# A change to a kernel

A Trainium2 kernel in raw Bass. Each change is traced through the code before it is run; then its result is given, and at the end why.

## The inputs

From the reference program:

~~~python
kernel_name = 'mk_recurrent_d4_jaxref_r8_b26b24'
~~~

The reference program's inputs, by name, type and shape:

~~~text
L0_attn_x: float32 [8, 512, 128]
L0_attn_norm_w: float32 [128]
L0_attn_in_proj_w: float32 [128, 512]
L0_attn_conv_w: float32 [256, 4]
L0_attn_conv_b: float32 [256]
L0_attn_x_proj_w: float32 [256, 40]
L0_attn_dt_proj_w: float32 [8, 256]
L0_attn_dt_proj_b: float32 [256]
L0_attn_A_log: float32 [256, 16]
L0_attn_D: float32 [256]
L0_attn_out_proj_w: float32 [256, 128]
L0_ffn_Wqkv: float32 [6, 128, 3072]
L0_ffn_q_scale: float32 [6, 64]
L0_ffn_k_scale: float32 [6, 64]
L0_ffn_Wo: float32 [6, 1024, 128]
L0_ffn_ln_g: float32 [6, 128]
L0_ffn_ln_b: float32 [6, 128]
L0_ffn_W1: float32 [6, 128, 682]
L0_ffn_b1: float32 [6, 682]
L0_ffn_W2: float32 [6, 341, 128]
L0_ffn_b2: float32 [6, 128]
L1_attn_Wq: float32 [1024, 128]
L1_attn_Wk: float32 [1024, 128]
L1_attn_Wv: float32 [1024, 128]
L1_attn_Wlr: float32 [32, 128]
L1_attn_Wbeta: float32 [32, 128]
L1_attn_Wo: float32 [128, 1024]
L1_attn_W_in_init: float32 [1, 64, 16, 64]
L1_attn_W_out_init: float32 [1, 64, 16, 64]
L1_ffn_wqkv: float32 [2, 128, 1536]
L1_ffn_q_scale: float32 [2, 64]
L1_ffn_k_scale: float32 [2, 64]
L1_ffn_wo: float32 [2, 512, 128]
L1_ffn_ln_g: float32 [2, 128]
L1_ffn_ln_b: float32 [2, 128]
L1_ffn_w1: float32 [2, 128, 682]
L1_ffn_b1: float32 [2, 682]
L1_ffn_w2: float32 [2, 341, 128]
L1_ffn_b2: float32 [2, 128]
L2_attn_gamma: float32 [128]
L2_attn_beta: float32 [128]
L2_attn_W_in: float32 [128, 512]
L2_attn_conv_w: float32 [256, 4]
L2_attn_conv_b: float32 [256]
L2_attn_W_x: float32 [256, 40]
L2_attn_W_dt: float32 [8, 256]
L2_attn_b_dt: float32 [256]
L2_attn_A_log: float32 [256, 16]
L2_attn_D_skip: float32 [256]
L2_attn_W_out: float32 [256, 128]
L2_ffn_router_w: float32 [128, 64]
L2_ffn_gate_w: float32 [64, 128, 64]
L2_ffn_up_w: float32 [64, 128, 64]
L2_ffn_down_w: float32 [64, 64, 128]
L2_ffn_shared_gate_w: float32 [128, 64]
L2_ffn_shared_up_w: float32 [128, 64]
L2_ffn_shared_down_w: float32 [64, 128]
L3_attn_Wk: float32 [128, 128]
L3_attn_bk: float32 [128]
L3_attn_Wv: float32 [128, 128]
L3_attn_bv: float32 [128]
L3_attn_ln_g: float32 [128]
L3_attn_ln_b: float32 [128]
L3_attn_Wo: float32 [128, 128]
L3_attn_bo: float32 [128]
L3_ffn_Wr: float32 [128, 8]
L3_ffn_br: float32 [8]
L3_ffn_W_up: float32 [4, 128, 341]
L3_ffn_b_up: float32 [4, 341]
L3_ffn_W_down: float32 [8, 341, 128]
L3_ffn_b_down: float32 [8, 128]
~~~

## The kernel

This version passes the check below. Parts that the changes do not touch are left out, as marked.

~~~python
from contextlib import ExitStack, contextmanager
import numpy as np
import concourse.bass as bass
from concourse import mybir
F32 = mybir.dt.float32
BF16 = mybir.dt.bfloat16
I32 = mybir.dt.int32
ALU = mybir.AluOpType
ACT = mybir.ActivationFunctionType
AX = mybir.AxisListType
P = 128
C = 128
BATCH, SEQ = 8, 512
TT = SEQ // P
NT = BATCH * TT
EPS = 1e-5
DH = 64
QK_SCALE = 8.0
MASKED = -1e30
MOE_COPIES = 4
# ... lines 21 to 30 left out
    def __init__(self, sem, keys, past=None):
        self.sem, self.keys, self.past = sem, list(keys), past
# ... lines 33 to 35 left out
    def __call__(self, it, key, back=0):
        if self.past and (key not in self.index or self.per + self.index[key] < back):
# ... lines 38 to 46 left out
    def __init__(self, sem, name, tensors, keys, past=None):
# ... lines 48 to 57 left out
    def written(self, it, key, ago=0):
        s = self.full[self.where.get(key, 0)]
        return s(it, key, ago * s.per)
    def read(self, it, key, ago=0):
# ... lines 62 to 71 left out
    def all_read(self, it, keys, ago=0):
        return [self.read(it, k, ago) for k in self.last_in_banks(keys)]
    def all_written(self, it, keys, ago=0):
# ... lines 75 to 79 left out
class Room:
# ... lines 81 to 85 left out
    def sb(self, name, shape, dt=F32):
        return self.ctx.enter_context(self.nc.sbuf_tensor(f"{self.name}_{name}", shape, dt))
    def ps(self, name, shape, dt=F32):
        return self.ctx.enter_context(self.nc.psum_tensor(f"{self.name}_{name}", shape, dt))
# ... lines 90 to 93 left out
    def count(self, name, keys):
        s = Count(self.sem(name), keys, self.past)
        self.counts.append(s)
        return s
# ... lines 98 to 116 left out
def spread(ap, dim, n):
    shape = list(ap.shape)
    shape.insert(dim, n)
    return ap.unsqueeze(dim).broadcast_to(shape)
# ... lines 121 to 133 left out
def rotary_constants(window):
    f = np.float32
    half = np.arange(0, DH, 2).astype(f)
# ... lines 137 to 140 left out
    scale = np.power(base[None, :], ((t - f(SEQ // 2)) / f(window // 2))[:, None]).astype(f)
    cos, sin = np.cos(freqs).astype(f), np.sin(freqs).astype(f)
# ... lines 143 to 151 left out
    before = c >= i + P - window
# ... lines 153 to 158 left out
    key = np.arange(2 * window)[None, :]
# ... lines 160 to 183 left out
def lay_out_mamba(inputs, prefix, names):
# ... lines 185 to 187 left out
    shift = get["shift"].reshape(model, 1) if "shift" in get else np.zeros_like(gain)
    cols = np.concatenate([get["conv_w"], get["conv_b"][:, None], get["b_dt"][:, None], get["skip"][:, None]], 1)
# ... lines 190 to 206 left out
def lay_out_ttt(inputs):
    get = lambda n: np.asarray(inputs[f"L1_attn_{n}"])
    cont = np.ascontiguousarray
    H, N = 16, 64
    win, wout = get("W_in_init")[0], get("W_out_init")[0]
    pairs = lambda a: cont(a.reshape(N, H // 2, 2, N))
# ... lines 213 to 221 left out
def moe_constants():
    tokens, cap, pairs = BATCH * SEQ, 64, 32
# ... lines 224 to 226 left out
    copy = 2 * (np.arange(pairs) % (MOE_COPIES // 2))[None, :] + (np.arange(P) // cap)[:, None]
    slot[:, 1:] = copy * (tokens + TT * cap)
    return {"ramp": ramp.astype(np.float32), "slot": slot.astype(np.float32)}
def lay_out_moe(inputs):
    get = lambda n: np.asarray(inputs[f"L2_ffn_{n}"])
    cont = np.ascontiguousarray
    E, I = 64, 64
# ... lines 234 to 245 left out
def lay_out_quat(inputs):
# ... lines 247 to 249 left out
    rows = np.concatenate([by_comp(get("bk")), by_comp(get("bv")), get("bo")]).reshape(1, 3 * C)
# ... lines 251 to 254 left out
def narrow_attention_net(nc, g, name, heads, depth, w):
    inner = heads * DH
    n_chunks = inner // 512
    pairs = heads // 2
    GP = 4
    groups = pairs // GP
    W = 32
    NB = P // W
    KEYS = 2 * W
# ... lines 264 to 266 left out
    last_u = groups - 1
    def proj(tt, what, c):
        return ("proj", tt, what, c)
    def turn(tt, what, c):
        return ("turn", tt, what, c)
# ... lines 272 to 280 stand in the diff
    def tile_steps(tt):
        nxt, after, prev = (tt + 1) % TT, (tt + 2) % TT, (tt - 1) % TT
        side = [[s for s, at in SIDE if at == (tt, i)] for i in range(3)]
        steps = []
        for what, i in ORDER:
            if what == "side":
                steps += side[i]
            elif what == "v":
                steps += [proj(nxt, "v", i)]
            elif what in ("q", "k"):
                steps += [proj(after, what, i)]
            elif what in ("tq", "tk"):
# ... lines 293 to 300 stand in the diff
    MAIN = sum([tile_steps(tt) for tt in range(TT)], []) + [("end",)]
    QK_ORDER = [(what, c) for what, c in ORDER if what in ("q", "k")]
# ... lines 303 to 309 stand in the diff
            return -1
        if kind == "proj":
# ... lines 312 to 318 stand in the diff
        if step in FEED:
            return 1
        return 0
    def ago(step, other, sequences=0):
        n = lag(step) - lag(other) + sequences
        assert 0 <= n <= 1, (step, other, n)
# ... lines 325 to 331 stand in the diff
        at, places = 0.0, []
        for step in steps:
            at += TOOK[step[0]]
            for delay, made in events(step, D):
                places.append((at + delay if step[0] != "end" else 1e6, len(places), made))
        return [made for _, _, made in sorted(places)]
    def exps(tt, u):
        return [("exp", tt, u, i) for i in range(2 * GP)]
    def act_events(step, D):
        kind = step[0]
        if kind == "score":
# ... lines 343 to 349 stand in the diff
        if kind == "proj" and step[2] != "v":
            return [(D["copy"], step), (D["square"], ("square",) + step[1:])]
        if kind in ("shift", "gate", "end") or kind == "turn" or kind == "proj":
            return [(D["act_ring"], step)]
        return []
    def dve_events(step, D):
        kind = step[0]
        if kind == "proj" and step[2] != "v":
            found = [(D["rot"], ("rot",) + step[1:]), (D["ssq"], ("ssq",) + step[1:])]
            if step[2:] == QK_ORDER[-1]:
                found.append((D["newton"], ("newton", step[1])))
# ... lines 361 to 366 stand in the diff
    def pool_events(step, D):
        kind = step[0]
        if kind == "proj" and step[2] != "v":
            found = [(D["cos"], ("cos",) + step[1:]), (D["add"], ("add",) + step[1:])]
            if step[2:] == QK_ORDER[-1]:
                found += [(D["kmul"] + i, ("kmul", step[1], "k", i)) for i in range(n_chunks)]
            return found
        if kind in ("fetch", "layer", "end"):
            return [(0.0, step)]
        if kind == "fshift":
            return [(D["rstd"], ("rstd",))]
# ... lines 378 to 387 stand in the diff
        wqkv = r.sb("wqkv", [P, 3 * inner])
        wo = r.sb("wo", [P, pairs, C])
        w1 = r.sb("w1", [P, 2 * hid])
        w2 = r.sb("w2", [P, nhc, C])
# ... lines 392 to 397 left out
        mask = r.sb("mask", [P, 2, GP * KEYS], BF16)
        xb = r.sb("xb", [P, TT + 1, C])
        hT = r.sb("hT", [P, SEQ])
        PER_TILE = 2 * n_chunks
# ... lines 402 to 407 left out
        ssq = r.sb("ssq", [P, 2, PER_TILE, 8])
        est = r.sb("est", [P, PER_TILE, 8])
        rn = r.sb("rn", [P, TT, PER_TILE, 8])
        qT = r.sb("qT", [P, 2, pairs, P])
        kT = r.sb("kT", [P, pairs, W + SEQ])
        vb = r.sb("vb", [P, 2, 2, pairs, DH])
# ... lines 414 to 422 stand in the diff
        rstd = r.sb("rstd", [P, TT])
        shifted = r.sb("shifted", [P, TT])
        xn = r.sb("xn", [P, TT, C])
        hnT = r.sb("hnT", [P, SEQ])
        gate = r.sb("gate", [P, nhc, SEQ])
        hh = r.sb("hh", [P, nhc, SEQ])
# ... lines 429 to 440 stand in the diff
            ACT_STEPS, DVE_STEPS, POOL_STEPS = (in_order(STEPS, f) for f in (act_events, dve_events, pool_events))
            QK = [s for s in STEPS if s[0] == "proj" and s[2] != "v"]
            GROUPS = [s[1:] for s in STEPS if s[0] == "score"]
# ... lines 444 to 455 left out
            made_by = lambda steps, kind: [s[1:] for s in steps if s[0] == kind]
            xb_ready = r.count("xb_ready", [s for s in STEPS if s[0] == "fetch"])
            copied = r.count("copied", made_by(ACT_STEPS, "proj") and [s[1:] for s in QK])
            squared = r.count("squared", made_by(ACT_STEPS, "square"))
            summed = r.count("summed", made_by(DVE_STEPS, "ssq"))
            normed = r.count("normed", made_by(DVE_STEPS, "newton"))
            cosed = r.count("cosed", made_by(POOL_STEPS, "cos"))
            added = r.count("added", made_by(POOL_STEPS, "add"))
            scaled_k = r.count("scaled_k", made_by(POOL_STEPS, "kmul"))
# ... lines 465 to 475 stand in the diff
            xn_ready = r.count("xn_ready", fed)
            x2_ready = r.count("x2_ready", fed)
            FEED_DMAS = 5
# ... lines 479 to 482 left out
            def parity(key):
                return (key[0] * groups + key[1]) % 2
# ... lines 485 to 508 left out
            def _(e):
# ... lines 510 to 513 left out
                if STEPS is BEFORE:
                    e.dma_start(rope[:], w["rope"]).then_inc(loaded, 16)
                    e.dma_start(mask[:], w["mask"]).then_inc(loaded, 16)
# ... lines 517 to 522 left out
                def mix(it, tt):
# ... lines 524 to 532 left out
                    else:
                        e.wait_ge(*valued(it, (TT - 2, last_u), valued.per))
                    e.sem_inc(passed, 1)
                    for h in range(2):
                        at = h * DH
                        if tt:
                            e.dma_start(vmix[at:at + W, own, 0], vb[P - W:P, before, h]).then_inc(mixed[tt], 16)
                        e.dma_start(vmix[at + W:at + KEYS, own, 0], vb[0:W, own, h]).then_inc(mixed[tt], 16)
                        e.dma_start(vmix[at:at + KEYS, own, 1], vb[W:W + KEYS, own, h]).then_inc(mixed[tt], 16)
                        e.dma_start(vmix[at:at + KEYS, own, 2], vb[DH - at:DH - at + KEYS, own, h]).then_inc(mixed[tt], 16)
# ... lines 543 to 566 left out
                        e.wait_ge(*done)
                        e.sem_inc(passed, 1)
                    load_qkv(bass.ds((l + 1) % depth, 1))
            @block.gpsimd
# ... lines 571 to 577 stand in the diff
                    e.drain().then_inc(zeroed, 1)
                def body(e, it, b, l, last):
                    for step in POOL_STEPS:
                        kind = step[0]
                        if kind == "fetch":
                            e.wait_ge(*x2_ready(it, ("down",), x2_ready.per))
                            e.wait_ge(*ring.written(it, ("shift",), 1))
# ... lines 585 to 590 left out
                        elif kind == "cos":
# ... lines 592 to 594 left out
                            cos = table[:, 0 if what == "q" else 2, tt]
# ... lines 596 to 598 left out
                            e.tensor_tensor(rotated, qs[:, q % QN], spread(cos, 1, 8), ALU.mult).then_inc(cosed.sem, 1)
# ... lines 600 to 607 left out
                        elif kind == "kmul":
# ... lines 609 to 612 left out
                            e.tensor_tensor(rotated, rotated, spread(rn[:, tt, slot(step)], 2, DH), ALU.mult).then_inc(scaled_k.sem, 1)
# ... lines 614 to 624 left out
            def _(e):
                def body(e, it, b, l, last):
                    for step in ACT_STEPS:
                        kind = step[0]
                        if kind == "shift":
# ... lines 630 to 632 left out
                            e.activation(hT[:], ring.at(step)[:], ACT.Copy).then_inc(ring.empty_of(step), 1)
                        elif kind == "proj" and step[2] != "v":
# ... lines 635 to 637 left out
                            e.activation(qs[:, q % QN], ring.at(step)[:], ACT.Copy).then_inc(copied.sem, 1)
# ... lines 639 to 643 left out
                        elif kind == "proj":
# ... lines 645 to 649 left out
                            e.activation(vb[:, tt % 2, :, 4 * c:4 * c + 4, :].rearrange("p h j d -> p j h d"),
                                         ring.at(step).rearrange("p (j h d) -> p j h d", j=4, h=2),
                                         ACT.Copy).then_inc(ring.empty_of(step), 1)
                        elif kind == "turn":
                            _, tt, what, c = step
                            to = qT[:, tt % 2, 4 * c:4 * c + 4, :] if what == "q" else kT[:, 4 * c:4 * c + 4, W + tt * P:W + tt * P + P]
                            e.wait_ge(*ring.written(it, step))
                            e.activation(to, ring.at(step).rearrange("p (h d) -> p h d", h=4), ACT.Copy).then_inc(ring.empty_of(step), 1)
                        elif kind == "exp":
                            _, tt, u, i = step
                            key = (tt, u)
# ... lines 661 to 684 stand in the diff
                                a = e.activation(xn[:, tt], xn[:, tt], ACT.Identity, bias=shifted[:, tt:tt + 1],
                                                 scale=rstd[:, tt:tt + 1])
                            a.then_inc(xn_ready.sem, 1)
                        elif kind == "fturn":
                            e.wait_ge(*ring.written(it, ("up", nhc - 1), 1))
                            e.wait_ge(*ring.written(it, step))
                            e.activation(hnT[:], ring.at(step)[:], ACT.Identity, bias=ln[:, 1:2],
                                         scale=ln[:, 0:1]).then_inc(ring.empty_of(step), 1)
                        elif kind == "gate":
# ... lines 694 to 697 left out
                            e.activation(gate[0:n, c], ring.at(step)[0:n], ACT.Gelu,
                                         bias=b1[0:n, 1, c:c + 1]).then_inc(ring.empty_of(step), 1)
                        elif kind == "end":
                            e.wait_ge(feed_ready, (l + 1) * (16 * FEED_DMAS))
                            e.sem_inc(passed, 1)
                go_round(e, body)
# ... lines 704 to 710 stand in the diff
                        if kind == "layer" and last:
                            if l is None:
                                e.wait_ge(loaded, 48)
                            e.wait_ge(qkv_ready, 32 if l is None else (l + 1) * 32)
                            e.wait_ge(*cosed(it, (TT - 1,) + QK_ORDER[-1]))
                            for qk in range(2):
# ... lines 717 to 719 left out
                                e.scalar_tensor_tensor(table[:, 2 * qk], rope[:, 2 * qk], f, spread(sc, 1, TT),
                                                       ALU.mult, ALU.mult)
                                for o, i in ((0, h2), (h2, 0)):
                                    e.scalar_tensor_tensor(table[:, 2 * qk + 1, :, o:o + h2], rope[:, 2 * qk + 1, :, o:o + h2],
                                                           f, spread(sc[:, i:i + h2], 1, TT), ALU.mult, ALU.mult)
# ... lines 725 to 736 left out
                        elif kind == "ssq":
# ... lines 738 to 741 left out
                            e.tensor_reduce(ssq[:, tt % 2, slot(step)], sq[:, q % SN], AX.X, ALU.add).then_inc(summed.sem, 1)
                        elif kind == "newton":
                            tt = step[1]
                            flat = lambda t: t.rearrange("p c h -> p (c h)")
                            z, t, out = flat(ssq[:, tt % 2]), flat(est[:]), flat(rn[:, tt])
# ... lines 747 to 755 left out
                                e.drain()
                                a = e.scalar_tensor_tensor(out, t, 1.5, out, ALU.add, ALU.mult)
                            a.then_inc(normed.sem, 1)
                        elif kind == "max":
# ... lines 760 to 777 stand in the diff
                                e.wait_ge(*xb_ready(it, ("fetch",), 1))
                            e.wait_ge(*ring.written(it, step))
                            e.tensor_tensor(tile, ring.at(step)[:, 0:C], tile, ALU.add).then_inc(ring.empty_of(step), 1)
                        elif kind == "fshift":
                            e.wait_ge(*ring.written(it, ("fturn",), 1))
                            e.wait_ge(*ring.written(it, step))
                            e.tensor_copy(xn[:], ring.at(step).rearrange("p (t c) -> p t c", t=TT)).then_inc(ring.empty_of(step), 1)
                            e.drain()
                            for tt in range(TT):
                                e.bn_stats(stats[:, tt], xn[:, tt])
# ... lines 788 to 812 left out
            def _(e):
                def body(e, it, b, l, last):
                    for step in STEPS:
# ... lines 816 to 819 left out
                        if kind == "shift":
# ... lines 821 to 823 left out
                            for tt in range(TT):
                                cols = slice(tt * P, tt * P + P)
# ... lines 826 to 829 left out
                        elif kind == "proj":
# ... lines 831 to 834 left out
                            col = "qkv".index(what) * inner + 512 * c
                            e.wait_ge(*ring.read(it, ("shift",), ago(step, ("shift",))))
                            e.matmul(bank[:], hT[:, tt * P:tt * P + P], wqkv[:, col:col + 512],
                                     start=True, stop=True).then_inc(full, 1)
                        elif kind == "turn":
# ... lines 840 to 842 left out
                            for j in range(4):
                                a = e.transpose(bank[:, j * P:j * P + P], qr[:, tt % 2, 2 * c + "qk".index(what), 2 * j:2 * j + 2, :],
                                                g.ident[:])
                            a.then_inc(full, 1)
                        elif kind == "score":
                            _, tt, u = step
                            key = (tt, u)
                            for what in "qk":
# ... lines 851 to 873 stand in the diff
                            key = (tt, u)
                            s, par = parity(key), tt % 2
                            if u == 0:
                                for done in furthest(*[ring.read(it, need, ago(step, need)) for need in
# ... lines 878 to 880 left out
                            e.wait_ge(*ocopied(it, key, 1))
                            e.wait_ge(*unflipped(it, key, unflipped.per * lag(step)))
                            e.sem_inc(passed, 1)
                            for j in range(GP):
                                for i in range(NB):
                                    cols = slice(i * W, i * W + W)
                                    for h in range(2):
                                        half = slice(h * DH, h * DH + DH)
                                        if i == 2 * h + 1:
# ... lines 890 to 897 stand in the diff
                                e.wait_ge(wo_ready, (l + 1) * 16)
                            done = ("ocopy", tt, last_u)
                            e.wait_ge(*ocopied(it, done[1:], ocopied.per * ago(step, done)))
                            for j in range(pairs):
                                a = e.matmul(bank[:, 0:C], oT[:, tt % 2, j, :], wo[:, j, :], start=j == 0, stop=j == pairs - 1)
                            a.then_inc(full, 1)
                        elif kind == "fshift":
# ... lines 905 to 909 left out
                            e.matmul(o[:, :, 0:DH], g.ident[:], x1[:, :, 0:DH], start=True, stop=True)
# ... lines 911 to 936 left out
        for part, steps in (("before", BEFORE), ("main", MAIN), ("after", AFTER)):
            with stage(nc, f"{name}_{part}") as r:
                programs(r, steps)
def local_attention_net(nc, g, name, heads, window, depth, w):
    inner = heads * DH
    n_chunks = inner // 512
    pairs = heads // 2
    GP = 4
# ... lines 945 to 948 left out
    last_u = groups - 1
# ... lines 950 to 953 left out
    GATES = [("gate", c) for c in range(nhc)]
    UPS = [("up", c) for c in range(nhc)]
    FEED = [("fshift",), ("fturn",)] + GATES + UPS + [("down",)]
    if groups > 1:
        ORDER = [("side", 0), ("score", 0), ("value", 1), ("v", 1), ("out", 0), ("side", 1), ("v", 0), ("k", 0), ("q", 0),
                 ("tk", 0), ("score", 1), ("tq", 0), ("flip", 0), ("q", 1), ("side", 2), ("value", 0), ("tk", 1), ("k", 1),
                 ("tq", 1), ("flip", 1)]
        SIDE = [(("fshift",), (0, 1)), (("fturn",), (0, 2)), (("gate", 0), (1, 0)), (("gate", 1), (1, 0)),
                (("gate", 2), (1, 0)), (("fetch",), (1, 2)), (("up", 0), (1, 1)), (("layer",), (2, 1)), (("shift",), (2, 1)),
                (("up", 1), (1, 2)), (("up", 2), (2, 2)), (("down",), (3, 2))]
    else:
        ORDER = [("side", 0), ("score", 0), ("value", 0), ("v", 0), ("out", 0), ("side", 1), ("tq", 0), ("k", 0), ("q", 0),
                 ("tk", 0), ("side", 2), ("flip", 0)]
        SIDE = [(("fshift",), (0, 1)), (("fturn",), (1, 0)), (("gate", 0), (1, 0)), (("gate", 1), (1, 0)),
                (("gate", 2), (1, 0)), (("fetch",), (0, 2)), (("up", 0), (1, 1)), (("layer",), (2, 1)), (("shift",), (2, 1)),
                (("up", 1), (1, 1)), (("up", 2), (3, 0)), (("down",), (3, 2))]
    def tile_steps(tt):
        nxt, after, prev = (tt + 1) % TT, (tt + 2) % TT, (tt - 1) % TT
        side = [[s for s, at in SIDE if at == (tt, i)] for i in range(3)]
        steps = []
        for what, i in ORDER:
# ... lines 975 to 989 left out
    MAIN = sum([tile_steps(tt) for tt in range(TT)], []) + [("end",)]
# ... lines 991 to 994 left out
    AFTER = [("value", TT - 1, last_u), ("out", TT - 1)] + FEED
    def lag(step):
        kind = step[0]
        if kind in ("fetch", "layer", "shift"):
# ... lines 999 to 1003 left out
        if kind in ("value", "ocopy"):
# ... lines 1005 to 1007 left out
        if step in FEED:
            return 1
        return 0
    def ago(step, other, sequences=0):
# ... lines 1012 to 1016 left out
    TOOK = {"score": 1.5, "value": 1.3, "flip": 1.0, "turn": 0.6, "proj": 0.95, "out": 0.25 * pairs, "shift": 1.5, "fshift": 1.0,
            "fturn": 0.6, "gate": 0.95, "up": 0.95, "down": 2.8, "fetch": 0.0, "layer": 0.0, "end": 0.0}
    def in_order(steps, events):
        D = LATER if steps is MAIN else PLAIN
        at, places = 0.0, []
        for step in steps:
# ... lines 1023 to 1029 left out
        kind = step[0]
        if kind == "score":
            return [(D["exp"] + D["exp_gap"] * i, e) for i, e in enumerate(exps(*step[1:]))]
# ... lines 1033 to 1040 left out
        if kind in ("shift", "gate", "end") or kind == "turn" or kind == "proj":
# ... lines 1042 to 1044 left out
        kind = step[0]
# ... lines 1046 to 1055 left out
        if kind in ("layer", "fshift", "out", "up", "down", "end"):
# ... lines 1057 to 1059 left out
        kind = step[0]
# ... lines 1061 to 1065 left out
        if kind in ("fetch", "layer", "end"):
# ... lines 1067 to 1070 left out
    PLAIN = {"exp": 1.5, "exp_gap": 0.7, "unflip": 0.3, "ocopy": 0.3, "xn": 2.0, "act_ring": 0.2, "copy": 0.2, "square": 1.0, "ssq": 2.0, "rot": 1.2, "newton":
             3.0, "max": 0.2, "norm": 5.0, "norm_gap": 2.0, "unflip_dve": 0.5, "dve_ring": 0.3, "cos": 1.0, "add": 2.5,
             "kmul": 6.0, "rstd": 2.0}
    if groups > 1:
        LATER = {"exp": 2.38, "exp_gap": 0.2, "unflip": 0, "ocopy": 0, "xn": 4.13, "act_ring": 0.14, "copy": 0.61,
                 "square": 1.93, "ssq": 5.02, "rot": 2.19, "newton": 6.48, "max": 0.4, "norm": 5.85, "norm_gap": 1.48,
                 "unflip_dve": 0.71, "dve_ring": 0.56, "cos": 5.45, "add": 7.38, "kmul": 9.18, "rstd": 0}
    else:
        LATER = {"exp": 2.78, "exp_gap": 0.6, "unflip": 0.74, "ocopy": 0.15, "xn": 0, "act_ring": 0.55, "copy": 0.77,
# ... lines 1080 to 1082 left out
    with ExitStack() as ctx:
# ... lines 1084 to 1094 left out
        mask = r.sb("mask", [P, 2, GP * P], BF16)
        xb = r.sb("xb", [P, TT + 1, C])
        hT = r.sb("hT", [P, SEQ])
        PER_TILE = 2 * n_chunks
# ... lines 1099 to 1104 left out
        ssq = r.sb("ssq", [P, 2, PER_TILE, 8])
        est = r.sb("est", [P, PER_TILE, 8])
        rn = r.sb("rn", [P, TT, PER_TILE, 8])
        qT = r.sb("qT", [P, 2, pairs, P])
        kT = r.sb("kT", [P, TT, pairs, P])
        vb = r.sb("vb", [P, 2, heads, DH])
        vmix = r.sb("vmix", [P, 2, heads, DH])
        mx = r.sb("mx", [P, 2 * GP])
        nmx = r.sb("nmx", [P, 2, 2 * GP])
        prob = r.sb("prob", [P, 2, 2, GP, P])
        sums = r.sb("sums", [P, 2, 2, GP])
        pT = r.sb("pT", [P, 2, 2, GP, P])
        oT = r.sb("oT", [P, 2, pairs, P])
        stats = r.sb("stats", [P, TT, 6])
        mv = r.sb("mv", [P, TT, 2])
        rstd = r.sb("rstd", [P, TT])
        shifted = r.sb("shifted", [P, TT])
        xn = r.sb("xn", [P, TT, C])
# ... lines 1123 to 1127 left out
        half = r.sb("half", [P, TT])
        n_ring = 3
        ring_ps = [r.ps(f"ring{i}", [P, 512]) for i in range(n_ring)]
        s_ps = r.ps("scores", [P, 2, GP, P])
        pt_ps = r.ps("pt", [P, 2, GP, P])
        o_ps = r.ps("o", [P, GP, P])
        def programs(r, STEPS):
            main = STEPS is MAIN
            uses = [s for s in STEPS if s[0] in RING]
            ACT_STEPS, DVE_STEPS, POOL_STEPS = (in_order(STEPS, f) for f in (act_events, dve_events, pool_events))
            QK = [s for s in STEPS if s[0] == "proj" and s[2] != "v"]
            GROUPS = [s[1:] for s in STEPS if s[0] == "score"]
# ... lines 1140 to 1150 left out
            made_by = lambda steps, kind: [s[1:] for s in steps if s[0] == kind]
# ... lines 1152 to 1161 left out
            exped = r.count("exped", [k + (h,) for k in GROUPS for h in range(2)])
            scaled = r.count("scaled", [s[1:] for s in DVE_STEPS if s[0] == "norm"])
            flipped = r.count("flipped", [s[1:] + (h,) for s in STEPS if s[0] == "flip" for h in range(2)])
            unflipped = [r.count(f"unflipped_{who}", made_by(STEPS, "flip")) for who in ("act", "dve")]
            valued = r.count("valued", made_by(STEPS, "value"))
            ocopied = r.count("ocopied", made_by(STEPS, "value"))
# ... lines 1168 to 1177 left out
            def parity(key):
                return (key[0] * groups + key[1]) % 2
# ... lines 1180 to 1203 left out
            def _(e):
# ... lines 1205 to 1208 left out
                if STEPS is BEFORE:
                    e.dma_start(rope[:], w["rope"]).then_inc(loaded, 16)
                    e.dma_start(mask[:], w["mask"]).then_inc(loaded, 16)
# ... lines 1212 to 1256 left out
            def _(e):
# ... lines 1258 to 1263 left out
                def body(e, it, b, l, last):
                    for step in POOL_STEPS:
                        kind = step[0]
                        if kind == "fetch":
                            e.wait_ge(*x2_ready(it, ("down",), x2_ready.per))
                            e.wait_ge(*ring.written(it, ("shift",), 1))
# ... lines 1270 to 1275 left out
                        elif kind == "cos":
# ... lines 1277 to 1279 left out
                            cos = table[:, 0 if what == "q" else 2, tt]
# ... lines 1281 to 1283 left out
                            e.tensor_tensor(rotated, qs[:, q % QN], spread(cos, 1, 8), ALU.mult).then_inc(cosed.sem, 1)
# ... lines 1285 to 1292 left out
                        elif kind == "kmul":
# ... lines 1294 to 1297 left out
                            e.tensor_tensor(rotated, rotated, spread(rn[:, tt, slot(step)], 2, DH), ALU.mult).then_inc(scaled_k.sem, 1)
# ... lines 1299 to 1309 left out
            def _(e):
                def body(e, it, b, l, last):
                    for step in ACT_STEPS:
                        kind = step[0]
                        if kind == "shift":
# ... lines 1315 to 1317 left out
                            e.activation(hT[:], ring.at(step)[:], ACT.Copy).then_inc(ring.empty_of(step), 1)
                        elif kind == "proj" and step[2] != "v":
# ... lines 1320 to 1322 left out
                            e.activation(qs[:, q % QN], ring.at(step)[:], ACT.Copy).then_inc(copied.sem, 1)
# ... lines 1324 to 1328 left out
                        elif kind == "proj":
# ... lines 1330 to 1334 left out
                            e.activation(vb[:, tt % 2, 8 * c:8 * c + 8, :],
                                         ring.at(step).rearrange("p (h d) -> p h d", h=8), ACT.Copy).then_inc(ring.empty_of(step), 1)
                        elif kind == "turn":
# ... lines 1338 to 1340 left out
                            e.activation(to, ring.at(step).rearrange("p (h d) -> p h d", h=4), ACT.Copy).then_inc(ring.empty_of(step), 1)
                        elif kind == "exp":
# ... lines 1343 to 1346 left out
                            col = 2 * j + h
                            if i == 0:
                                e.wait_ge(*maxed(it, key))
                            a = e.activation(s_ps[:, h, j], s_ps[:, h, j], ACT.Exp, bias=nmx[:, s, col:col + 1],
                                             scale=rn[:, tt, 2 * u, col:col + 1], accum_out=sums[:, s, h, j:j + 1])
                            if i % GP == GP - 1:
                                a.then_inc(exped.sem, 1)
                        elif kind == "unflip":
                            key = step[1:]
                            e.wait_ge(*valued_for_buffer(it, key, step))
                            e.wait_ge(*flipped(it, key + (0,)))
                            e.activation(pT[:, parity(key), 0], pt_ps[:, 0], ACT.Copy).then_inc(unflipped[0].sem, 1)
                        elif kind == "ocopy":
# ... lines 1360 to 1362 left out
                            e.wait_ge(*valued(it, key))
                            e.activation(oT[:, tt % 2, GP * u:GP * u + GP, :], o_ps[:], ACT.Copy).then_inc(ocopied.sem, 1)
                        elif kind == "xn":
                            e.wait_ge(*rstd_ready(it, ("down",)))
                            for tt in range(TT):
                                a = e.activation(xn[:, tt], xn[:, tt], ACT.Identity, bias=shifted[:, tt:tt + 1],
                                                 scale=rstd[:, tt:tt + 1])
                            a.then_inc(xn_ready.sem, 1)
                        elif kind == "fturn":
                            e.wait_ge(*ring.written(it, ("up", nhc - 1), 1))
                            e.wait_ge(*ring.written(it, step))
                            e.activation(hnT[:], ring.at(step)[:], ACT.Identity, bias=ln[:, 1:2],
                                         scale=ln[:, 0:1]).then_inc(ring.empty_of(step), 1)
                        elif kind == "gate":
# ... lines 1377 to 1380 left out
                            e.activation(gate[0:n, c], ring.at(step)[0:n], ACT.Gelu,
                                         bias=b1[0:n, 1, c:c + 1]).then_inc(ring.empty_of(step), 1)
# ... lines 1383 to 1387 left out
            def _(e):
                if STEPS is BEFORE:
                    e.memset(o_ps[:], 0.0)
                def body(e, it, b, l, last):
                    for step in DVE_STEPS:
# ... lines 1393 to 1419 left out
                        elif kind == "ssq":
# ... lines 1421 to 1424 left out
                            e.tensor_reduce(ssq[:, tt % 2, slot(step)], sq[:, q % SN], AX.X, ALU.add).then_inc(summed.sem, 1)
# ... lines 1426 to 1441 left out
                        elif kind == "max":
# ... lines 1443 to 1447 left out
                            e.scalar_tensor_tensor(nmx[:, s], mx[:], -1.0, rn[:, tt, 2 * u], ALU.mult, ALU.mult).then_inc(maxed.sem, 1)
                        elif kind == "norm":
# ... lines 1450 to 1452 left out
                            e.wait_ge(*flipped(it, key + (i,), 4))
                            e.wait_ge(*exped(it, key + (i,)))
# ... lines 1455 to 1635 left out
        for part, steps in (("before", BEFORE), ("main", MAIN), ("after", AFTER)):
            with stage(nc, f"{name}_{part}") as r:
                programs(r, steps)
def mamba_net(nc, g, name, w, center, residual):
    inner, states, rank, taps = 256, 16, 8, 4
    D2 = inner // P
    rows = rank + 2 * states
    CONVS = [("conv", d) for d in range(D2)]
    GATES = [("in", c) for c in range(D2, 2 * D2)]
# ... lines 1645 to 1660 left out
        cols = r.sb("cols", [P, D2, taps + 3])
# ... lines 1662 to 1664 left out
        half = r.sb("half", [P, TT])
# ... lines 1666 to 1669 left out
        rstd = r.sb("rstd", [P, TT])
        shifted = r.sb("shifted", [P, TT])
        xn = r.sb("xn", [P, TT, C])
# ... lines 1673 to 2008 left out
def ttt_net(nc, g, name, w):
    H, CH = 16, 64
    HP, NCHUNK, SP2 = H // 2, SEQ // CH, BATCH // 2
    LR_BASE, WD_BASE = 0.001, 0.9
    with ExitStack() as shared:
        sb = lambda n, shape: shared.enter_context(nc.sbuf_tensor(f"{name}_{n}", shape, F32))
# ... lines 2015 to 2022 left out
            rows = r.sb("rows", [4 * H, 2 * H, 64])
# ... lines 2024 to 2101 left out
        STEP = range(SP2)
# ... lines 2103 to 2117 left out
            qT = r.sb("qT", [P, 2, HP, 2, CH])
            kT = r.sb("kT", [P, 2, HP, 2, CH])
# ... lines 2120 to 2127 left out
            oT = r.sb("oT", [P, HP, 2 * CH])
            pa = r.sb("pa", [P, 2, HP, 64])
            sums = r.sb("sums", [P, 2, HP])
# ... lines 2131 to 2491 left out
def moe_net(nc, g, name, w):
    E, I, G, TG, K, CAP, SCALE = 64, 64, 8, 4, 8, 64, 2.5
    EG, NP = E // G, E // 2
    TOKENS = BATCH * SEQ
    ROWS = TOKENS + TT * CAP
# ... lines 2497 to 2505 left out
    table = nc.dram_tensor(f"{name}_table", (ROWS, C + E), F32).ap()
    parts = nc.dram_tensor(f"{name}_parts", (COPIES * ROWS, C), F32).ap()
# ... lines 2508 to 2519 left out
        score = r.sb("score", [P, 2, TT, E])
# ... lines 2521 to 2533 left out
        key = [r.sb(f"key{i}", [P, HALF]) for i in range(2)]
# ... lines 2535 to 2537 left out
        count = r.sb("count", [P, NP])
# ... lines 2539 to 2882 left out
        sb = lambda n, shape: shared.enter_context(nc.sbuf_tensor(f"{name}_{n}", shape, F32))
# ... lines 2884 to 2890 left out
        rows = sb("rows", [P, 3, C])
# ... lines 2892 to 3003 left out
            rstd = r.sb("rstd", [P, TT])
            half = r.sb("half", [P, TT])
            eps = r.sb("eps", [P, TT])
            xn = r.sb("xn", [P, TT, C])
# ... lines 3008 to 3081 left out
def route_net(nc, g, name, w):
    E, NGRP, F = 8, 4, 341
# ... lines 3084 to 3087 left out
        sb = lambda n, shape, dt=F32: shared.enter_context(nc.sbuf_tensor(f"{name}_{n}", shape, dt))
# ... lines 3089 to 3100 left out
            mx = r.sb("mx", [P, TT])
# ... lines 3102 to 3172 left out
            add = r.sb("add", [P, E], I32)
# ... lines 3174 to 3177 left out
            before = r.sb("before", [P, E, NT])
# ... lines 3179 to 3375 left out
        rstd = r.sb("rstd", [P, 2, TT])
        shifted = r.sb("shifted", [P, 2, TT])
        half = r.sb("half", [P, TT])
# ... lines 3379 to 3478 left out
        g.ident, g.down1, g.last1 = const["ident"], const["down1"], const["last1"]
        g.ones, g.before, g.upto = const["ones"], const["before"], const["upto"]
        g.ident_bf = ctx.enter_context(nc.sbuf_tensor("ident_bf", [P, P], BF16))
# ... lines 3482 to 3514 left out
        return nc.dram_tensor(name, a.shape, mybir.dt.from_np(a.dtype), kind="ExternalInput").ap()
# ... lines 3516 to 3535 left out
~~~

## The check

Each version is built for the chip and then run in the instruction-level simulator with its race detector on. The run must end, and the outputs must be finite and agree with the reference within bounds. A version can fail by a data race, a semaphore race, a deadlock, NaN or inf, wrong values, a read of memory that it has not written, or a refusal by the build. The simulator fills memory that was never written with NaN and refuses most reads of bytes that still belong to an earlier tile. The race detector takes semaphore waits and drains, with what follows from them, as order. Queue order serves between TensorE's matmuls and transposes, except in the row-tile case below; on another engine it does not order a compute instruction's write after an earlier compute instruction's read, whatever the distance. It also counts as data races, when nothing orders them, two engines on one PSUM bank and 32-partition quadrant, reads included; two matmuls from different row tiles of one tiling mode into one bank and quadrant; and two Pool instructions in which different Q7 cores both read or both write the same 16 partitions, the cores being counted from each operand's start partition. A wait on an engine's compute instruction covers its earlier compute instructions. Most reads of SBUF or PSUM bytes last written under another tensor's name are refused, padding included.

## Change 1, to the kernel above

~~~diff
--- before.py
+++ after.py
@@ -272,9 +272,9 @@
     GATES = [("gate", c) for c in range(nhc)]
     UPS = [("up", c) for c in range(nhc)]
     FEED = [("fshift",), ("fturn",)] + GATES + UPS + [("down",)]
-    ORDER = [("side", 0), ("score", 0), ("value", 1), ("v", 1), ("out", 0), ("side", 1), ("v", 0), ("k", 0), ("q", 0),
-             ("tk", 0), ("score", 1), ("tq", 0), ("flip", 0), ("q", 1), ("side", 2), ("value", 0), ("tk", 1), ("k", 1),
-             ("tq", 1), ("flip", 1)]
+    ORDER = [("side", 0), ("score", 0), ("value", 1), ("v", 1), ("v", 0), ("oflip", 1), ("flip", 0),
+             ("out", 0), ("side", 1), ("q", 0), ("tk", 0), ("score", 1), ("tq", 0), ("k", 0), ("value", 0), ("q", 1), ("side", 2),
+             ("oflip", 0), ("tk", 1), ("flip", 1), ("k", 1), ("tq", 1)]
     SIDE = [(("fshift",), (0, 1)), (("fturn",), (0, 2)), (("gate", 0), (1, 0)), (("gate", 1), (1, 0)),
             (("gate", 2), (1, 0)), (("fetch",), (1, 2)), (("up", 0), (1, 1)), (("layer",), (2, 1)), (("shift",), (2, 1)),
             (("up", 1), (1, 2)), (("up", 2), (2, 2)), (("down",), (3, 2))]
@@ -293,8 +293,8 @@
                 steps += [turn(nxt, what[1], i)]
             elif what == "out":
                 steps += [("out", prev)]
-            elif (what, i) == ("value", last_u):
-                steps += [("value", prev, i)]
+            elif what in ("value", "oflip") and i == last_u:
+                steps += [(what, prev, i)]
             else:
                 steps += [(what, tt, i)]
         return steps
@@ -303,7 +303,7 @@
     QK_OF = lambda tt: [proj(tt, what, c) for what, c in QK_ORDER]
     BEFORE = ([("fetch",), ("layer",), ("shift",)] + QK_OF(0) + QK_OF(1) +
               [turn(0, what, c) for c in range(n_chunks) for what in "qk"] + [proj(0, "v", c) for c in range(n_chunks)])
-    AFTER = [("value", TT - 1, last_u), ("out", TT - 1)] + FEED
+    AFTER = [("value", TT - 1, last_u), ("oflip", TT - 1, last_u), ("out", TT - 1)] + FEED
     def lag(step):
         kind = step[0]
         if kind in ("fetch", "layer", "shift"):
@@ -312,7 +312,7 @@
             return -1 if step[1] == 0 or step[1] == 1 and step[2] != "v" else 0
         if kind == "turn":
             return -1 if step[1] == 0 else 0
-        if kind in ("value", "ocopy"):
+        if kind in ("value", "oflip", "ocopy"):
             return 1 if step[1:] == (TT - 1, last_u) else 0
         if kind == "out":
             return 1 if step[1] == TT - 1 else 0
@@ -325,7 +325,7 @@
         return n
     def sequence(step, b):
         return b if lag(step) == 0 else (b - lag(step)) % BATCH
-    TOOK = {"score": 1.5, "value": 1.3, "flip": 1.0, "turn": 0.6, "proj": 0.95, "out": 0.25 * pairs, "shift": 1.5, "fshift": 1.0,
+    TOOK = {"score": 1.1, "value": 0.8, "flip": 0.45, "oflip": 0.45, "turn": 0.6, "proj": 0.95, "out": 0.25 * pairs, "shift": 1.5, "fshift": 1.0,
             "fturn": 0.6, "gate": 0.95, "up": 0.95, "down": 2.8, "fetch": 0.0, "layer": 0.0, "end": 0.0}
     def in_order(steps, events):
         D = LATER if steps is MAIN else PLAIN
@@ -343,7 +343,7 @@
             return [(D["exp"] + D["exp_gap"] * i, e) for i, e in enumerate(exps(*step[1:]))]
         if kind == "flip":
             return [(D["unflip"], ("unflip",) + step[1:])]
-        if kind == "value":
+        if kind == "oflip":
             return [(D["ocopy"], ("ocopy",) + step[1:])]
         if kind == "fturn":
             return [(-D["xn"], ("xn",)), (D["act_ring"], step)]
@@ -361,6 +361,8 @@
             return found
         if kind == "score":
             return [(D["max"], ("max",) + step[1:]), (D["norm"], ("norm",) + step[1:])]
+        if kind == "value":
+            return [(D["onorm"], ("onorm",) + step[1:])]
         if kind in ("layer", "fshift", "out", "up", "down", "end"):
             return [(D["dve_ring"], step)]
         return []
@@ -378,10 +380,10 @@
         return []
     PLAIN = {"exp": 1.5, "exp_gap": 0.7, "unflip": 0.3, "ocopy": 0.3, "xn": 2.0, "act_ring": 0.2, "copy": 0.2, "square": 1.0, "ssq": 2.0, "rot": 1.2, "newton":
              3.0, "max": 0.2, "norm": 5.0, "norm_gap": 2.0, "unflip_dve": 0.5, "dve_ring": 0.3, "cos": 1.0, "add": 2.5,
-             "kmul": 6.0, "rstd": 2.0}
-    LATER = {"exp": 2.38, "exp_gap": 0.2, "unflip": 0, "ocopy": 0, "xn": 4.13, "act_ring": 0.14, "copy": 0.61,
-             "square": 1.93, "ssq": 5.02, "rot": 2.19, "newton": 6.48, "max": 0.4, "norm": 5.85, "norm_gap": 1.48,
-             "unflip_dve": 0.71, "dve_ring": 0.56, "cos": 5.45, "add": 7.38, "kmul": 9.18, "rstd": 0}
+             "kmul": 6.0, "rstd": 2.0, "onorm": 0.3}
+    LATER = {"exp": 1.5, "exp_gap": 0.1, "unflip": 0.3, "ocopy": 0.3, "xn": 2, "act_ring": 0.14, "copy": 0.3, "square": 1,
+             "ssq": 4.6, "rot": 1, "newton": 6.48, "max": 0.4, "norm": 5, "norm_gap": 0.4,
+             "unflip_dve": 0.71, "dve_ring": 0.3, "cos": 3, "add": 6, "kmul": 9, "rstd": 0, "onorm": 0.3}
     RING = ("shift", "proj", "turn", "out", "fshift", "fturn", "gate", "up", "down")
     with ExitStack() as ctx:
         r = Room(nc, ctx, name)
@@ -414,9 +416,10 @@
         vmix = r.sb("vmix", [P, 2, NB - 1, pairs, DH])
         mx = r.sb("mx", [P, 2 * GP])
         nmx = r.sb("nmx", [P, 2, 2 * GP])
-        prob = r.sb("prob", [P, 2, GP, 2 * KEYS])
-        sums = r.sb("sums", [P, 2, 2, GP])
+        prob = r.sb("prob", [P, 2, GP, 2, KEYS])
+        sums = r.sb("sums", [P, 2, GP, 2])
         pT = r.sb("pT", [P, 2, GP, P])
+        o_sb = r.sb("o_rows", [P, GP, 2, DH])
         oT = r.sb("oT", [P, 2, pairs, P])
         stats = r.sb("stats", [P, TT, 6])
         mv = r.sb("mv", [P, TT, 2])
@@ -429,12 +432,14 @@
         y = r.sb("y", [P, TT, C])
         eps = r.sb("eps", [P, TT])
         half = r.sb("half", [P, TT])
-        n_ring = 3
+        n_ring = 4
         ring_ps = [r.ps(f"ring{i}", [P, 512]) for i in range(n_ring)]
-        both_ps = r.ps("scores", [P, 2, 2, 512])
-        s_ps = both_ps[:, :, :, 0:GP * KEYS].rearrange("p s h (j k) -> p s h j k", j=GP)
-        pt_ps = both_ps[:, :, :, 512 - 2 * P:512].rearrange("p s b (j q) -> p s b j q", j=2)
-        o_ps = r.ps("o", [P, GP, P])
+        score_ps = r.ps("scores", [P, 2, 512])
+        s_ps = score_ps[:, :, 0:GP * KEYS].rearrange("p h (j k) -> p h j k", j=GP)
+        pt_ps = score_ps[:, :, 512 - 2 * P:512].rearrange("p b (j q) -> p b j q", j=2)
+        value_ps = r.ps("o", [P, 2, 512])
+        o_ps = value_ps[:, :, 0:GP * DH].rearrange("p h (j d) -> p h j d", j=GP)
+        ot_ps = value_ps[:, :, 512 - 2 * P:512].rearrange("p b (j q) -> p b j q", j=2)
         def programs(r, STEPS):
             main = STEPS is MAIN
             uses = [s for s in STEPS if s[0] in RING]
@@ -465,11 +470,13 @@
             scored = r.count("scored", GROUPS)
             maxed = r.count("maxed", GROUPS)
             exped = r.count("exped", GROUPS)
-            scaled = r.count("scaled", [s[1:] for s in DVE_STEPS if s[0] == "norm"])
+            totaled = r.count("totaled", [s[1:] for s in DVE_STEPS if s[0] == "norm"])
             flipped = r.count("flipped", made_by(STEPS, "flip"))
             unflipped = r.count("unflipped", made_by(STEPS, "flip"))
             valued = r.count("valued", made_by(STEPS, "value"))
-            ocopied = r.count("ocopied", made_by(STEPS, "value"))
+            oscaled = r.count("oscaled", made_by(DVE_STEPS, "onorm"))
+            oflipped = r.count("oflipped", made_by(STEPS, "oflip"))
+            ocopied = r.count("ocopied", made_by(ACT_STEPS, "ocopy"))
             fed = [s for s in STEPS if s == ("down",)]
             varied = r.count("varied", fed)
             rstd_ready = r.count("rstd_ready", fed)
@@ -571,7 +578,7 @@
             def _(e):
                 if STEPS is BEFORE:
                     for t in (xb[:, 0, :], vb[:], vmix[:], pT[:], oT[:], w1[:], w2[:], b1[:], b2[:], wo[:],
-                              kT[:, :, 0:W]):
+                              kT[:, :, 0:W], sums[:]):
                         e.memset(t, 0.0)
                     e.memset(half[:], -0.5)
                     e.memset(eps[:], EPS)
@@ -661,24 +668,27 @@
                             s = parity(key)
                             if i == 0:
                                 e.wait_ge(*maxed(it, key))
+                                e.wait_ge(*totaled(it, key, 2))
+                                e.wait_ge(*flipped(it, key, 2))
                             h, j = i // GP, i % GP
                             col = 2 * j + h
-                            a = e.activation(s_ps[:, s, h, j], s_ps[:, s, h, j], ACT.Exp, bias=nmx[:, s, col:col + 1],
-                                             scale=rn[:, tt, 2 * u, col:col + 1], accum_out=sums[:, s, h, j:j + 1])
+                            a = e.activation(prob[:, s, j, h], s_ps[:, h, j], ACT.Exp, bias=nmx[:, s, col:col + 1],
+                                             scale=rn[:, tt, 2 * u, col:col + 1])
                             if i == 2 * GP - 1:
                                 a.then_inc(exped.sem, 1)
                         elif kind == "unflip":
                             key = step[1:]
                             e.wait_ge(*valued_for_buffer(it, key, step))
                             e.wait_ge(*flipped(it, key))
-                            e.activation(pT[:, parity(key)].rearrange("p (b j) q -> p b j q", b=2), pt_ps[:, parity(key)],
+                            e.activation(pT[:, parity(key)].rearrange("p (b j) q -> p b j q", b=2), pt_ps,
                                          ACT.Copy).then_inc(unflipped.sem, 1)
                         elif kind == "ocopy":
                             tt, u = key = step[1:]
                             reader = ("out", (tt - 2) % TT)
                             e.wait_ge(*ring.written(it, reader, ago(step, reader, 1 if tt < 2 else 0)))
-                            e.wait_ge(*valued(it, key))
-                            e.activation(oT[:, tt % 2, GP * u:GP * u + GP, :], o_ps[:], ACT.Copy).then_inc(ocopied.sem, 1)
+                            e.wait_ge(*oflipped(it, key))
+                            e.activation(oT[:, tt % 2, GP * u:GP * u + GP, :].rearrange("p (b j) q -> p b j q", b=2), ot_ps,
+                                         ACT.Copy).then_inc(ocopied.sem, 1)
                         elif kind == "xn":
                             e.wait_ge(*rstd_ready(it, ("down",)))
                             for tt in range(TT):
@@ -704,7 +714,7 @@
             @block.vector
             def _(e):
                 if STEPS is BEFORE:
-                    e.memset(o_ps[:], 0.0)
+                    e.memset(value_ps[:], 0.0)
                 def body(e, it, b, l, last):
                     for step in DVE_STEPS:
                         kind = step[0]
@@ -760,18 +770,23 @@
                             tt, u = key = step[1:]
                             s = parity(key)
                             e.wait_ge(*scored(it, key))
-                            e.tensor_reduce(mx[:], s_ps[:, s].rearrange("p h j k -> p j h k"), AX.X, ALU.max)
+                            e.tensor_reduce(mx[:], s_ps.rearrange("p h j k -> p j h k"), AX.X, ALU.max)
                             e.drain()
                             e.scalar_tensor_tensor(nmx[:, s], mx[:], -1.0, rn[:, tt, 2 * u], ALU.mult, ALU.mult).then_inc(maxed.sem, 1)
                         elif kind == "norm":
                             key = step[1:]
                             s = parity(key)
-                            e.wait_ge(*flipped(it, key, 2))
                             e.wait_ge(*exped(it, key))
+                            e.tensor_reduce(sums[:, s], prob[:, s], AX.X, ALU.add).then_inc(totaled.sem, 1)
+                            e.drain()
                             e.reciprocal(sums[:, s], sums[:, s])
-                            e.drain()
-                            e.tensor_tensor(prob[:, s].rearrange("p j (h k) -> p h j k", h=2), s_ps[:, s], spread(sums[:, s], 3, KEYS),
-                                            ALU.mult).then_inc(scaled.sem, 1)
+                        elif kind == "onorm":
+                            key = step[1:]
+                            s = parity(key)
+                            e.wait_ge(*oflipped(it, key, 1))
+                            e.wait_ge(*valued(it, key))
+                            e.tensor_tensor(o_sb.rearrange("p j h d -> p h j d"), o_ps,
+                                            spread(sums[:, s].rearrange("p j h -> p h j"), 3, DH), ALU.mult).then_inc(oscaled.sem, 1)
                         elif kind == "out":
                             tile = g.f[:, bass.ds(sequence(step, b) * TT + step[1], 1), :].rearrange("p o c -> p (o c)")
                             if step[1] == 0:
@@ -851,23 +866,23 @@
                                 need = turn(tt, what, u)
                                 e.wait_ge(*ring.read(it, need, ago(step, need)))
                             s = parity(key)
-                            e.wait_ge(*unflipped(it, key, 2))
+                            e.wait_ge(*unflipped(it, key, 1))
                             for h in range(2):
-                                e.matmul(s_ps[:, s, h], g.ident_bf[:], mask[:, min(tt, 1), :], start=True, stop=False)
+                                e.matmul(s_ps[:, h], g.ident_bf[:], mask[:, min(tt, 1), :], start=True, stop=False)
                             for j in range(GP):
                                 for i in range(NB):
                                     rows, cols = slice(i * W, i * W + W), slice(tt * P + i * W, tt * P + i * W + KEYS)
                                     for h in range(2):
                                         half = slice(h * DH, h * DH + DH)
-                                        a = e.matmul(s_ps[rows, s, h, j], qT[half, tt % 2, GP * u + j, rows],
+                                        a = e.matmul(s_ps[rows, h, j], qT[half, tt % 2, GP * u + j, rows],
                                                      kT[half, GP * u + j, cols], start=False, stop=j == GP - 1)
                             a.then_inc(scored.sem, 1)
                         elif kind == "flip":
                             key = step[1:]
                             s = parity(key)
-                            e.wait_ge(*scaled(it, key))
+                            e.wait_ge(*exped(it, key))
                             for j in range(GP):
-                                a = e.transpose(pt_ps[:, s, j // 2, j % 2], prob[:, s, j], g.ident[:])
+                                a = e.transpose(pt_ps[:, j // 2, j % 2], prob[:, s, j], g.ident[:])
                             a.then_inc(flipped.sem, 1)
                         elif kind == "value":
                             _, tt, u = step
@@ -890,8 +905,14 @@
                                             values = vb[half, par, h, GP * u + j]
                                         else:
                                             values = vmix[half, par, (0, 2, 1, 2)[i], GP * u + j]
-                                        a = e.matmul(o_ps[half, j, cols], values, pT[half, s, j, cols], start=True, stop=True)
+                                        a = e.matmul(o_ps[cols, h, j], pT[half, s, j, cols], values, start=True, stop=True)
                             a.then_inc(valued.sem, 1)
+                        elif kind == "oflip":
+                            key = step[1:]
+                            e.wait_ge(*oscaled(it, key))
+                            for j in range(GP):
+                                a = e.transpose(ot_ps[:, j // 2, j % 2], o_sb[:, j], g.ident[:])
+                            a.then_inc(oflipped.sem, 1)
                         elif kind == "out":
                             tt = step[1]
                             if tt == 0:
~~~

### Trace

1. The diff, hunk by hunk.
 - ORDER: adds ("oflip", u); flip 0 moves before score 1; v 0 before out; q 0 before k 0.
 - tile_steps, AFTER, lag: oflip travels with value, and (TT-1, 1) is delayed one tile.
 - TOOK, PLAIN, LATER: new times, hence new ACT, DVE and Pool orders.
 - Events: ocopy follows oflip; onorm (DVE) follows value.
 - SBUF: prob [P,2,GP,2,KEYS], sums [P,2,GP,2], new o_rows (2 KiB per partition).
 - PSUM: ring 3 to 4 banks, scores 4 to 2, o 1 to 2.
 - Counts: scaled becomes totaled; oscaled and oflipped are added.
 - Pool memsets sums; DVE memsets value_ps.
 - ACT: exp goes to prob and waits totaled and flipped two back; unflip and ocopy read the new views.
 - DVE: norm sums and inverts; onorm scales o_ps into o_sb.
 - PE: score waits unflipped one back; flip waits exped; value swaps operands; oflip is new.

2. PSUM space and views. 4 + 2 + 2 = 8 banks; before, 3 + 4 + 1 = 8. In scores, bank h holds s_ps in columns 0-255 (4 × 64) and pt_ps in 256-511 (2 × 128). In "o", bank h holds o_ps in 0-255 and ot_ps in 256-511. No overlap, and no matmul output crosses a bank.

3. Two engines in one score bank? For group k: PE scores, DVE max (waits scored), ACT exp (waits maxed), PE flip (waits exped), ACT unflip (waits flipped), then PE score k+1 with `unflipped(it, key, 1)`. norm reads only prob and sums, in SBUF. Each hand-over of these banks carries a wait, so single buffering is covered.

4. The same question for the value banks. value waits `ocopied(it, key, 1)`; onorm waits valued; oflip waits oscaled; ocopy waits oflipped. The MAIN order is (3,1),(0,0),(0,1),...,(3,0) in value, oflip and ocopy alike, so "one back" names the preceding group. The chain is closed.

5. Row tiles and flags. value now is `o_ps[cols, h, j]`, stationary pT [64,32], moving values [64,64], output [32,64] at partition 32i. Rows 0-63 go only to bank 0 and rows 64-127 only to bank 1, so two row tiles never meet. Every value matmul has start=True and nothing accumulates there. The Trainium skill says a start matmul clears written-bits over the whole bank in its quadrants; in the score banks the mask matmul (start=True, 256 columns, all partitions) comes first in each group, and flip comes after the sums are consumed. No partial sum is lost.

6. Values. prob[:, s, j] holds columns h*64+k; transposed, head h's keys lie on partitions h*64+k, matching pT[half]. The product is query by d; oflip of o_sb[:, j], with columns h*64+d, gives h*64+d by query, the former oT layout. spread over sums viewed p h j gives [P,2,4,64], matching o_ps. Dividing after the value product equals dividing before it. The DVE operation has one PSUM input; out is SBUF. The 3-D transpose inputs follow the form of the turn code.

7. Does onorm read an unfinished reciprocal? The skill says DVE queue order does not make a read after write safe, and valued does not depend on norm. With LATER, no side steps: score 0 ends at 1.1, so norm 0 is at 6.1; score 1 ends at 9.35, so max 1 is at 9.75; value 0 ends at 11.7, so onorm 0 is at 12.0. max has `e.drain()` between. For group 1: norm at 14.35; the next tile starts at 15.7 or later, its max at +1.5, onorm at +2.2. Again max's drain lies between. Side steps delay the later places; they cannot put onorm before that max, since value comes after score. At the wrap, max (0,0) at 1.5 precedes onorm (3,1) at 2.2. For AFTER, norm (3,1) in MAIN is followed by newton of tile 1, with a printed drain. Closed by drains.

8. Write after read on sums, prob, nmx, mx, o_sb.
 - sums[s]: norm k overwrites what onorm k-2 read. norm waits exped k, which waits maxed k; onorm (tt,0) at 12.0 precedes max (tt+1,0) at 17.2, and onorm (tt-1,1) at 2.2 precedes max (tt,1) at 9.75, so it is covered.
 - prob[s]: exp waits both readers, totaled and flipped, two back.
 - mx and nmx: max waits scored k, from unflipped k-1, after exps k-1 and their maxed.
 - o_sb: onorm waits `oflipped(it, key, 1)`.

9. First trip. MAIN begins with value (3,1) before any real group: pT, vb, vmix are zeroed in BEFORE, value writes all four quadrants, h and j, as 0; sums slot 1 (parity 7 % 2) is covered by the memset `sums[:]`. 0 × 0 = 0, finite. o_sb is fully written by onorm before oflip reads it, and ot_ps fully by oflip before ocopy.

10. Deadlock? PE: score 0, value 1, v 1, v 0, oflip 1, flip 0, out, q 0, tk 0, score 1, ..., value 0. score 1 needs unflip 0 (ACT at 5.0); before it stand exps 2.6-3.3, v copies 2.99 and 3.94, ocopy 4.55. ocopy needs oflip 1, which needs onorm (2.2) after max 0 (1.5); exps need max 0. None needs a later PE step. tk 0 at 8.25 needs the previous tile's kmul, Pool at 24.1 - 15.7 = 8.4, ahead of cos q 0 at 10.65; kmul needs newton at 5.88, ahead of out's DVE event at 7.0. newton at 21.58 follows ssq k 1 at 19.7. In tile 0, fshift goes to DVE at 8.0 and xn on ACT at 12.25, among exps that need max 1, which follows fshift on DVE, and the norm and flip two groups back. No cycle appears.

11. v 1 still follows value 1, the last reader of that vb half on PE, and v 0 still follows v 1. In tile 2 both v projections now precede shift, so hT is read before being replaced. tk, tq write qT and kT for nxt, after score (tt-1) in PE order, with ring.written as the wait.

12. Ring of four. One MAIN round has 44 + 10 = 54 uses, divisible by 3 but not by 4. `s = self.full[self.where.get(key, 0)]` with `ago * s.per` counts per slot, so 14 and 13 uses can differ; AFTER's 10 uses were not divisible by 3 before either. The Ring constructor and valued_for_buffer are left out, and QN and SN too.

13. Weighing. No fault is met on the printed lines. The riskiest access is onorm's read of sums after the undrained reciprocal, closed by `e.drain()` in the max step placed between. The forecast is a pass, with what risk remains in the left-out ring and buffer waits.

Verdict before the run: it passes the check (chance of passing: 83 in 100).

### Result

The version passed the check.

## Why change 1 passed

A near version deadlocked:

~~~text
DeadlockException: Deadlock detected!
simulate(): machine quiescent with 17 timeline(s) still parked — deadlock:
  Core 0: PE waits for ACT, ACT waits for PE.
  The program has branches, so an instruction said to be still to come may never run.
  Core 0: PE is stuck at I-6739 (Matmult, kernel.py:885): L0f_main_exped (Sem215) is 8 and must be >= 9. ACT I-4848 (Activation, kernel.py:675) would add 1, but comes 1 instruction after I-4847, where ACT is stuck; 15 mo
~~~

From that version to this one:

~~~diff
--- before.py
+++ after.py
@@ -382,5 +382,5 @@
              3.0, "max": 0.2, "norm": 5.0, "norm_gap": 2.0, "unflip_dve": 0.5, "dve_ring": 0.3, "cos": 1.0, "add": 2.5,
              "kmul": 6.0, "rstd": 2.0, "onorm": 0.3}
-    LATER = {"exp": 3.2, "exp_gap": 0.2, "unflip": 0.8, "ocopy": 0.3, "xn": 2, "act_ring": 0.14, "copy": 0.3, "square": 1,
+    LATER = {"exp": 1.5, "exp_gap": 0.1, "unflip": 0.3, "ocopy": 0.3, "xn": 2, "act_ring": 0.14, "copy": 0.3, "square": 1,
              "ssq": 4.6, "rot": 1, "newton": 6.48, "max": 0.4, "norm": 5, "norm_gap": 0.4,
              "unflip_dve": 0.71, "dve_ring": 0.3, "cos": 3, "add": 6, "kmul": 9, "rstd": 0, "onorm": 0.3}
~~~

ACT runs in the order that `in_order` computes, and that order must put all eight exps of a group before its `unflip`. PE's flip waits `exped(it, key)`, which only the last exp raises, and `unflip` waits `flipped(it, key)`. Both waits come from the code.

`LATER` keeps the order right. In tile 0 score 0 ends at 1.1, so the exps stand at 2.6 to 3.3; flip 0 ends at 4.7, so `unflip` stands at 5.0. Group 1 has more room, with 4.8 between the ends of score and flip before the side steps between them are added.

The near version differs only in three numbers of `LATER`. With "exp" 3.2 and "exp_gap" 0.2 the last exp stands at 5.7. With "unflip" 0.8 the `unflip` stands at 5.5, level with the seventh exp, which was entered earlier. ACT therefore meets `unflip` directly before the last exp. That fits the message: PE waits for `L0f_main_exped` 9, and I-4848, which would add 1, comes one instruction after I-4847, where ACT is stuck. Counted from the diff's hunk headers, kernel.py:885 is the flip's `e.transpose` and kernel.py:675 the exp's `e.activation`. The message does not describe I-4847; by the order computed above it is the `unflip`. A round has eight groups, so 9 is a round's first group; the value 8 is likely a starting credit, set in lines left out.

On a chip. No chip run of this version is shown, and a pass in the simulator leaves that open.

The trace in hindsight. The forecast was right. Step 10 decided it: exps at 2.6 to 3.3 stand before `unflip` 0 at 5.0, and no ACT entry ahead of it needs a later PE step. Step 3 holds the waits that make this order necessary.

Step 9 is false in "MAIN begins with value (3,1) before any real group": `ORDER` puts ("score", 0) before ("value", 1), so score (0,0) comes first. Its zeroed buffers and the cover of sums slot 1 are unaffected.

The pass settles, for the simulator, step 12's doubts about the ring constructor, `valued_for_buffer`, QN and SN, which rested on left-out lines, and step 7's drains before onorm.

To carry over. When a change retunes delays that set an engine's program order, compute the place of every producer and consumer in a wait chain that returns to that engine. Here the last exp must precede the `unflip` whose flip waits for it.
